# A change to a kernel

A Trainium2 kernel in raw Bass. Each change is traced through the code before it is run; then its result is given, and at the end why.

## The inputs

From the reference program:

~~~python
kernel_name = 'mk_seq_postln_d1_jaxref_r4_56b29e'
~~~

The reference program's inputs, by name, type and shape:

~~~text
L0_attn_x: float32 [8, 1024, 256]
L0_attn_mask: int32 [2, 512]
L0_attn_Wq: float32 [256, 256]
L0_attn_Wk: float32 [256, 256]
L0_attn_Wv: float32 [256, 256]
L0_attn_gq: float32 [16]
L0_attn_bq: float32 [16]
L0_attn_gk: float32 [16]
L0_attn_bk: float32 [16]
L0_attn_Wo: float32 [256, 256]
L0_attn_bo: float32 [256]
L0_ffn_wqkv: float32 [2, 256, 1536]
L0_ffn_q_scale: float32 [2, 64]
L0_ffn_k_scale: float32 [2, 64]
L0_ffn_wo: float32 [2, 512, 256]
L0_ffn_ln_g: float32 [2, 256]
L0_ffn_ln_b: float32 [2, 256]
L0_ffn_w1: float32 [2, 256, 1364]
L0_ffn_b1: float32 [2, 1364]
L0_ffn_w2: float32 [2, 682, 256]
L0_ffn_b2: float32 [2, 256]
~~~

## The kernel

This version passes the check below. Parts that the changes do not touch are left out, as marked.

~~~python
from contextlib import ExitStack
import concourse.bass as bass
from concourse import mybir
F32 = mybir.dt.float32
F32R = mybir.dt.float32r
BF16 = mybir.dt.bfloat16
ALU = mybir.AluOpType
ACT = mybir.ActivationFunctionType
AX = mybir.AxisListType
P = 128
BANK = 512
EPS = 1e-5
LEAD = P
def wait_alone(eng, sem, value, spare):
    eng.wait_ge(sem, value)
    eng.sem_inc(spare, 1)
def causal_attention(nc, x, w_qkv, w_out, ln_g, ln_b, b_out, ident_in, mask_in, x_mid):
    B, L, E = x.shape
    TILES = L // P
    KC = E // P
    D = 16
    GROUPS = 4
    HG = 4
    GW = 3 * HG * D
    QW = HG * D
    CH = BANK // P
    CHUNKS = TILES // CH
    UNITS = CHUNKS * HG * CH
    BLOCKS = CHUNKS * HG
    TCH = sum(-(-(i + 1) // CH) for i in range(TILES)) * HG
    NT = 3
    assert TCH % NT == 0
    with ExitStack() as ctx:
        def sb(name, shape, dt):
            return ctx.enter_context(nc.sbuf_tensor(name, shape, dt))
        def ps(name, shape, dt=F32):
            return ctx.enter_context(nc.psum_tensor(name, shape, dt))
        def sem(name):
            return ctx.enter_context(nc.semaphore(name))
# ... lines 40 to 53 left out
        qk = sb("a_qk", [P, 2, TILES * HG, D], F32)
# ... lines 55 to 62 left out
        NP = 2
# ... lines 64 to 75 left out
        S = [ps(f"a_S{i}", [P, 2 * BANK]) for i in range(2)]
        T = [ps(f"a_T{i}", [P, BANK]) for i in range(NT)]
        O = ps("a_O", [P, BANK])
# ... lines 79 to 112 left out
        pv_done = sem("a_pv_done")
# ... lines 114 to 126 left out
        spare = sem("a_spare")
        def v_at(tile, off):
            return v_st[:, tile, :].rearrange("p (h n) -> p h n", h=HG)[:, :, off:off + D]
# ... lines 130 to 136 left out
        def _(sp):
# ... lines 138 to 153 left out
            with sp.Fori(0, B) as b:
# ... lines 155 to 157 left out
                sp.dma_start(x_mid[0, bass.ds(LEAD + b * (L + 1) + 1, L), :].rearrange("(t p) e -> p t e", p=P),
                             xb[:, :, :]).then_inc(d_y, 16)
                wait_alone(sp, d_y, b * 16 + 16, spare)
            for s in range(3):
                sp.wait_ge(d_z[s], 3 * 16)
# ... lines 163 to 187 left out
        def _(pe):
            pe.wait_ge(w_ready, 2 * KC + 4)
            with pe.Fori(0, B) as b:
# ... lines 191 to 198 left out
                with pe.Fori(0, GROUPS) as g:
# ... lines 200 to 230 left out
                    def scores(q):
                        c, j, ii = unit[q]
                        i, r, p = c * CH + ii, j % 2, j // 2
                        w = (i + 1) * P
                        if q == 0:
                            pe.wait_ge(pt_act, n * 4 + 4)
                            pe.wait_ge(pt_dve, n * 4 + 4)
                            pe.wait_ge(v_hi_done, n * 4 + 4)
                            pe.wait_ge(v_lo_done, n * 4 + 4)
                        if q >= 2:
                            pe.wait_ge(exp_done, n * UNITS + q)
                        out = S[q % 2]
                        for k0 in range(0, w, BANK):
                            k1 = min(w, k0 + BANK)
                            pe.matmul(out[:, k0:k1], qT[64 * r:64 * r + 64, p, i * P:(i + 1) * P],
                                      kT[64 * r:64 * r + 64, p, k0:k1], start=True, stop=(k1 < w))
                        pe.matmul(out[:, i * P:w], ident_b[:, :], mask_b[:, :], start=False, stop=True,
                                  ).then_inc(s_done, 1)
                    def turn(q):
                        pe.wait_ge(prob_ok, n * UNITS + q + 1)
                        for z in range(first_tch[q], first_tch[q + 1]):
                            _, k0, k1 = tch[z]
                            if z >= NT:
                                pe.wait_ge(tlo_done, n * TCH + z - NT + 2)
                            for kt in range(k0, k1):
                                t = pe.transpose(T[z % NT][:, (kt - k0) * P:(kt - k0 + 1) * P],
                                                 prob[:, q % NP, kt * P:(kt + 1) * P], ident[:, :])
                            t.then_inc(t_done, 1)
                    def mix(v):
                        c, j = v // HG, v % HG
                        pe.wait_ge(tlo_done, n * TCH + first_tch[CH * v + CH] + 1)
                        if j == 0 and c:
                            pe.wait_ge(olo_done, n * CHUNKS + c + 1)
                        for kt in range((c + 1) * CH):
                            off = max(0, kt - c * CH) * P
                            for a in (pT_hi[:, v % 2], pT_lo):
                                mm = pe.matmul(O[:, off:BANK], v_st[:, kt, j * P:(j + 1) * P], a[:, kt, off:BANK],
                                               start=(j == 0 and kt == 0 and a is not pT_lo),
                                               stop=(j == HG - 1 and kt == (c + 1) * CH - 1 and a is pT_lo))
                        mm.then_inc(pv_done, 1)
                    for q in range(UNITS + 3):
                        if q < UNITS:
# ... lines 273 to 287 left out
        def _(act):
            act.nop().then_inc(exp_done, 1)
            with act.Fori(0, B) as b:
                for m in range(TILES // 2):
                    act.wait_ge(xT_done, b * (TILES // 2) + m + 1)
                    act.activation(xT_hi[:, :, 2 * m * P:(2 * m + 2) * P],
                                   pX[m].rearrange("p (k n) -> p k n", k=KC), ACT.Copy).then_inc(xT_hi_done, 1)
                with act.Fori(0, GROUPS) as g:
                    n = b * GROUPS + g
                    for m in range(TILES // 2):
                        act.wait_ge(qkv_done, n * 4 + m + 1)
                        src = pX[m][:, 0:2 * GW].rearrange("p (i s h d) -> p i s h d", i=2, s=3, h=HG)
                        for s in range(2):
                            act.activation(qk[:, s, 2 * m * HG:(2 * m + 2) * HG, :].rearrange(
                                "p (i h) d -> p i (h d)", i=2), src[:, :, s].rearrange("p i h d -> p i (h d)"),
                                ACT.Copy).then_inc(qk_ready, 1)
                        for i in range(2):
                            t = act.activation(v_at(2 * m + i, 0), src[:, i, 2], ACT.Copy)
# ... lines 306 to 311 left out
                    act.activation(parts[:, 0, :, 0:2, :], qkc[:, 0].unsqueeze(2).broadcast_to([P, TILES * HG, 2, D]),
                                   ACT.Copy).then_inc(part_hi, 1)
                    act.activation(parts[:, 1, :, 0:4:2, :], qkc[:, 1].unsqueeze(2).broadcast_to([P, TILES * HG, 2, D]),
                                   ACT.Copy).then_inc(part_hi, 1)
                    for z in range(0, 8, 2):
                        s, p, c = z // 4, z // 2 % 2, z % 2
                        act.wait_ge(pt_done, n * 8 + z + 1)
                        act.activation((qT, kT)[s][:, p, c * BANK:(c + 1) * BANK], pR[z % 4][:, :],
                                       ACT.Copy).then_inc(pt_act, 1)
                    def expo(q):
                        c, j, ii = unit[q]
                        w = (c * CH + ii + 1) * P
                        act.wait_ge(max_done, n * UNITS + q + 1)
                        if q >= NP:
                            act.wait_ge(t_done, n * TCH + first_tch[q - NP + 1])
                        act.activation(prob[:, q % NP, 0:w], S[q % 2][:, 0:w], ACT.Exp, bias=stats[:, 0, q:q + 1],
                                       accum_out=stats[:, 1, q:q + 1]).then_inc(exp_done, 1)
                    def turned(q):
                        c, j, ii = unit[q]
                        v = q // CH
                        if v >= 2 and ii == 0:
                            act.wait_ge(pv_done, n * BLOCKS + v - 1)
                        for z in range(first_tch[q], first_tch[q + 1]):
                            _, k0, k1 = tch[z]
                            act.wait_ge(t_done, n * TCH + z + 1)
                            act.activation(pT_hi[:, v % 2, k0:k1, ii * P:(ii + 1) * P],
                                           T[z % NT][:, 0:(k1 - k0) * P].rearrange("p (k n) -> p k n", n=P),
                                           ACT.Copy).then_inc(thi_done, 1)
                    def taken(c):
                        act.wait_ge(pv_done, n * BLOCKS + (c + 1) * HG)
                        act.activation(oT_hi[:, bass.ds(g, 1), c * BANK:(c + 1) * BANK], O[:, :],
                                       ACT.Copy).then_inc(ohi_done, 1)
                    for q in range(UNITS + 4):
                        if q < UNITS:
# ... lines 346 to 353 left out
        def _(dve):
            count = [0]
            def chain(ins, base):
                count[0] += 1
                ins.then_inc(link, 1)
                dve.wait_ge(link, base + count[0])
# ... lines 360 to 381 left out
            LINKS = 4
            with dve.Fori(0, B) as b:
# ... lines 384 to 388 left out
                with dve.Fori(0, GROUPS) as g:
# ... lines 390 to 399 left out
                    dve.wait_ge(qk_ready, n * 8 + 8)
                    qk_m = qk[:, :, :, :].rearrange("p s m d -> p (s m) d")
                    cen_m = qkc[:, :, :, :].rearrange("p s m d -> p (s m) d")
                    M = 2 * TILES * HG
# ... lines 404 to 415 left out
                    for s in range(2):
                        t = dve.tensor_tensor(
                            qkc[:, s].rearrange("p (t h) d -> p t (h d)", h=HG),
                            qk[:, s].rearrange("p (t h) d -> p t (h d)", h=HG),
                            b_row[:, s].rearrange("p h d -> p (h d)").unsqueeze(1).broadcast_to([P, TILES, QW]), ALU.add)
                    t.then_inc(norm_done, 1)
# ... lines 422 to 435 left out
                    def maximum(q):
                        c, j, ii = unit[q]
                        w = (c * CH + ii + 1) * P
                        dve.wait_ge(s_done, n * UNITS + q + 1)
                        dve.tensor_reduce(stats[:, 0, q:q + 1], S[q % 2][:, 0:w], AX.X, ALU.max,
                                          negate=True).then_inc(max_done, 1)
                    def total(q):
                        dve.wait_ge(exp_done, n * UNITS + q + 2)
                        dve.reciprocal(stats[:, 2, q:q + 1], stats[:, 1, q:q + 1]).then_inc(rec_done, 1)
                    def turned(q):
                        c, j, ii = unit[q]
                        v = q // CH
                        if ii == 0 and v >= 1:
                            dve.wait_ge(pv_done, n * BLOCKS + v)
                        for z in range(first_tch[q], first_tch[q + 1]):
                            _, k0, k1 = tch[z]
                            dve.wait_ge(thi_done, n * TCH + z + 1)
                            dve.tensor_tensor(pT_lo[:, k0:k1, ii * P:(ii + 1) * P],
                                              T[z % NT][:, 0:(k1 - k0) * P].rearrange("p (k n) -> p k n", n=P),
                                              pT_hi[:, v % 2, k0:k1, ii * P:(ii + 1) * P].bitcast(F32),
                                              ALU.subtract).then_inc(tlo_done, 1)
                    def taken(c):
                        dve.wait_ge(ohi_done, n * CHUNKS + c + 1)
                        dve.tensor_tensor(oT_lo[:, bass.ds(g, 1), c * BANK:(c + 1) * BANK], O[:, :],
                                          oT_hi[:, bass.ds(g, 1), c * BANK:(c + 1) * BANK].bitcast(F32),
                                          ALU.subtract).then_inc(olo_done, 1)
# ... lines 462 to 478 left out
                for i in range(TILES):
                    if i == 0:
                        wait_alone(dve, bns_done, (b + 1) * TILES, spare)
                    dve.bn_aggr(mv[:, i, :], bn[:, i, :]).then_inc(agg_done, 1)
                dve.wait_ge(agg_done, (b + 1) * TILES)
# ... lines 484 to 490 left out
def local_layers(nc, xs, B, out, rot, rot_scale, w_qkv, w_out, ident_in, mask_in, ln_gb, w1, b1, w2, b2):
    LAYERS = 2
    L, E = out.shape[1], out.shape[2]
    H, D = 8, 64
    W = H * D
    KC = E // P
    OC = W // P
    TILES = L // P
    U = 4
    TURNS = TILES // U
    assert TURNS == 2
    TL = B * TILES
    NQ = B * TURNS
    HH = H // 2
    HID = w1.shape[3] // 2
    FT = -(-HID // P)
    FR = [min(P, HID - f * P) for f in range(FT)]
    GT = 4
    NG = L // P // GT
    with ExitStack() as ctx:
        def keep(name, shape, dt):
            return ctx.enter_context(nc.sbuf_tensor(name, shape, dt))
        def ps(name, shape, dt=F32):
            return ctx.enter_context(nc.psum_tensor(name, shape, dt))
        def sem(name):
            return ctx.enter_context(nc.semaphore(name))
# ... lines 517 to 540 left out
        F = [ps(f"l_F{i}", [P, BANK]) for i in range(3)]
        S = ps("l_S", [P, HH, 2 * P])
        T = ps("l_T", [P, 2, BANK])
        O = ps("l_O", [P, BANK])
        d_c = [sem(f"l_d_c{i}") for i in range(14)]
        const_ok = sem("l_const_ok")
        split = sem("l_split")
        phase = sem("l_phase")
        spare = sem("l_spare")
        place = ExitStack()
        xt = keep("l_xt", [P, U, E], F32)
        osb = keep("l_osb", [P, H, D], F32)
        def sb(name, shape, dt):
            return place.enter_context(nc.sbuf_tensor(name, shape, dt))
        h2 = sb("l_h2", [P, U, P], F32)
        hT_hi = sb("l_hT_hi", [P, KC, P], F32R)
        hT_lo = sb("l_hT_lo", [P, KC, P], F32R)
        qk = sb("l_qk", [P, 2, W], F32)
        sq = sb("l_sq", [P, 2 * H, D], F32)
        ss = sb("l_ss", [P, 2, 2 * H], F32)
        rn = sb("l_rn", [P, 2, 2 * H], F32)
        ta = sb("l_ta", [P, 2, H, D], F32)
        tb = sb("l_tb", [P, 2, H, D], F32)
        qd = sb("l_qd", [P, 2, H, 2, D], F32)
        q_st = sb("l_q_st", [P, H, P], F32R)
        mx = sb("l_mx", [P, 4, H], F32)
        prob = sb("l_prob", [P, H, 2, P], F32)
        pT_hi = sb("l_pT_hi", [P, 2, HH, 2, P], F32R)
        pT_lo = sb("l_pT_lo", [P, 2, HH, 2, P], F32R)
        oT_hi = sb("l_oT_hi", [P, OC, P], F32R)
        oT_lo = sb("l_oT_lo", [P, OC, P], F32R)
        yb = sb("l_yb", [P, 2, E], F32)
        d_x = [sem(f"l_d_x{i}") for i in range(U)]
        d_h = [sem(f"l_d_h{i}") for i in range(U)]
        d_y = [sem(f"l_d_y{i}") for i in range(2)]
        hT_done = sem("l_hT_done")
        hT_hi_ok = sem("l_hT_hi_ok")
        hT_lo_ok = sem("l_hT_lo_ok")
        proj_done = [sem(f"l_{n}_done") for n in "qkv"]
        copy_ok = [sem(f"l_{n}_copy_ok") for n in "qk"]
        sq_ok = [sem(f"l_{n}_sq_ok") for n in "qk"]
        sum_ok = [sem(f"l_{n}_sum_ok") for n in "qk"]
        ss_ok = [sem(f"l_{n}_ss_ok") for n in "qk"]
        rn_ok = [sem(f"l_{n}_rn_ok") for n in "qk"]
        vhi_ok = sem("l_vhi_ok")
        vlo_ok = sem("l_vlo_ok")
        q_terms = sem("l_q_terms")
        q_first = sem("l_q_first")
        qr_ok = sem("l_qr_ok")
        k_terms = sem("l_k_terms")
        k_rot = sem("l_k_rot")
        k_first = sem("l_k_first")
        kr_ok = sem("l_kr_ok")
        qkT_done = sem("l_qkT_done")
        st_hi_ok = sem("l_st_hi_ok")
# ... lines 596 to 603 left out
        pT_lo_ok = sem("l_pT_lo_ok")
        pv_done = sem("l_pv_done")
        osb_ok = sem("l_osb_ok")
        oT_done = sem("l_oT_done")
# ... lines 608 to 612 left out
        FZ = (F[0], F[1], F[2], F[1])
        FP = (F[1], F[2], F[0])
# ... lines 615 to 629 left out
        A = [F[0], T[:, 0, :]]
        G = [F[1], T[:, 1, :]]
        ZT = [S[:, :, :].rearrange("p h n -> p (h n)")[:, 0:BANK], S[:, :, :].rearrange("p h n -> p (h n)")[:, BANK:]]
        Y = [F[2], O]
# ... lines 634 to 653 left out
        ENGINES = 5
        def meet(eng, k):
            eng.drain().then_inc(phase, 1)
            wait_alone(eng, phase, ENGINES * k, spare)
        def next_tile(q, u):
            return bass.ds(q * U + u + 1, 1) if u < U - 1 else bass.ds(U - q * U, 1)
        block = ctx.enter_context(nc.Block())
        @block.sync
        def _(sp):
# ... lines 663 to 665 left out
            with sp.Fori(0, LAYERS) as l:
                SPLITS = 2 * (2 * KC + KC + 2)
# ... lines 668 to 673 left out
                for n, src in enumerate(parts):
                    if n:
                        sp.wait_ge(split, l * SPLITS + 2 * n)
                    src = src if len(src.shape) == 2 else src.rearrange("p a b -> p (a b)")
                    sp.dma_start(stage[:, 0:src.shape[1]], src).then_inc(d_c[7], 16)
                def load(r, v):
                    sp.dma_start(xt[:, v, :], xs[l, bass.ds(r + 1, P), :]).then_inc(d_x[v], 16)
                    sp.dma_start(h2[:, v, :], xs[l, bass.ds(r, P), P:E]).then_inc(d_h[v], 16)
                def store(r, c, v):
                    sp.wait_ge(y_ok, c + 2)
                    sp.dma_start(xs[2, bass.ds(r + 1, P), :], yb[:, v, :]).then_inc(d_y[v], 16)
                load(LEAD, 0)
                with sp.Fori(0, B) as b:
                    with sp.Fori(0, TURNS) as q:
                        m = (l * B + b) * TURNS + q
                        row = LEAD + b * (L + 1) + q * (U * P)
                        for u in range(U):
                            load(row + ((u + 1) * P if u < U - 1 else U * P + q), (u + 1) % U)
                            store(row + (u - 1) * P if u else row + q - (P + 1), U * m + l + u, u % 2)
                store(LEAD + B * (L + 1) - 1 - P, (l + 1) * TL + l, 0)
                wait_alone(sp, d_y[0], (l + 1) * (TL // 2 + 1) * 16 + 1, spare)
                wait_alone(sp, d_y[1], (l + 1) * (TL // 2) * 16 + 1, spare)
                meet(sp, 2 * l + 1)
                with sp.Fori(0, B) as b:
                    with sp.Fori(0, NG) as g:
# ... lines 699 to 705 left out
                        sp.dma_start(xs[1, bass.ds(r + 1, GT * P), :].rearrange("(t p) e -> p t e", p=P),
                                     my[:, :, :]).then_inc(d_my, 16)
                        wait_alone(sp, d_my, 16 * (m + 1), spare)
                meet(sp, 2 * l + 2)
            with sp.Fori(0, B) as b:
                with sp.Fori(0, NG) as g:
# ... lines 712 to 718 left out
                    sp.dma_start(out[b, bass.ds(g * (GT * P), GT * P), :].rearrange("(t p) e -> p t e", p=P),
                                 my[:, :, :]).then_inc(d_fo, 16)
                    wait_alone(sp, d_fo, 16 * (m + 1), spare)
        @block.gpsimd
        def _(pool):
            pool.memset(half[:, :], -0.5).then_inc(gch, 1)
            for t in (k_hi, k_lo):
                pool.memset(t[:, :, 1, :].bitcast(F32), 0.0).then_inc(const_ok, 1)
            for t in (v_hi, v_lo):
                pool.memset(t[:, 1, :, :].bitcast(F32), 0.0).then_inc(const_ok, 1)
            pool.memset(xt[:, :, :], 0.0).then_inc(const_ok, 1)
            pool.memset(osb[:, :, :], 0.0).then_inc(const_ok, 1)
            pool.wait_ge(gch, 1)
            with pool.Fori(0, LAYERS) as l:
                def front(f, tile, v):
                    wait_alone(pool, copy_ok[1], f + 1, spare)
                    k3 = qk[:, 1, :].rearrange("p (h d) -> p h d", h=H)
                    def row(z, a, c):
                        return tab[:, tile, z, a:c].broadcast_to([P, H, c - a])
                    pool.tensor_tensor(ta[:, 1], k3, row(2, 0, D), ALU.mult)
                    pool.tensor_tensor(tb[:, 1, :, 0:D // 2], k3[:, :, D // 2:D], row(3, 0, D // 2), ALU.mult)
                    pool.tensor_tensor(tb[:, 1, :, D // 2:D], k3[:, :, 0:D // 2], row(3, D // 2, D),
                                       ALU.mult).then_inc(k_terms, 1)
                    pool.wait_ge(k_terms, f + 1)
                    pool.tensor_tensor(ta[:, 1], ta[:, 1], tb[:, 1], ALU.add).then_inc(k_rot, 1)
                    pool.wait_ge(ss_ok[1], f + 1)
                    pool.tensor_tensor(rn[:, v, H:2 * H], ss[:, 1, H:2 * H], half[:, 0:H], ALU.pow).then_inc(rn_ok[1], 1)
                    pool.wait_ge(rn_ok[1], f + 1)
                    pool.wait_ge(k_rot, f + 1)
                    pool.tensor_tensor(qd[:, 1, :, 0, :], ta[:, 1],
                                       rn[:, v, H:2 * H].unsqueeze(2).broadcast_to([P, H, D]),
                                       ALU.mult).then_inc(k_first, 1)
                    pool.wait_ge(ss_ok[0], f + 1)
                    pool.tensor_tensor(rn[:, v, 0:H], ss[:, 1, 0:H], half[:, 0:H], ALU.pow).then_inc(rn_ok[0], 1)
                front(l * (TL + 1), slice(0, 1), 0)
                with pool.Fori(0, B) as b:
                    with pool.Fori(0, TURNS) as q:
                        m = (l * B + b) * TURNS + q
                        for u in range(U):
                            front(U * m + l + u + 1, next_tile(q, u), (u + 1) % 2)
                meet(pool, 2 * l + 1)
                with pool.Fori(0, B) as b:
# ... lines 761 to 780 left out
        def _(pe):
            pe.wait_ge(const_ok, 6 + 2)
            with pe.Fori(0, LAYERS) as l:
                wait_alone(pe, split, (l + 1) * 2 * (3 * KC + 2), spare)
                def turn_x(f, v, loads):
                    pe.wait_ge(d_x[v], 16 * loads)
                    pe.wait_ge(d_h[v], 16 * loads)
                    pe.transpose(T[:, 1, 0:P], xt[:, v, 0:P], ident[:, :])
                    pe.transpose(T[:, 1, P:2 * P], h2[:, v, :], ident[:, :]).then_inc(hT_done, 1)
                def project(f, s):
                    if s == 1:
                        pe.wait_ge(hT_lo_ok, f + 1)
                    elif s == 0:
                        pe.wait_ge(st_lo_ok, 4 * f + 1)
                    else:
                        pe.wait_ge(st_lo_ok, 4 * f + 2)
                    ops = [(a, w, k) for k in range(KC) for a, w in ((hT_hi, wq_hi), (hT_lo, wq_hi), (hT_hi, wq_lo))]
                    for z, (a, w, k) in enumerate(ops):
                        mm = pe.matmul(FP[s][:, :], a[:, k, :], w[:, k, s * W:(s + 1) * W],
                                       start=(z == 0), stop=(z == len(ops) - 1))
                    mm.then_inc(proj_done[s], 1)
                def stack(f, z):
                    s, hf = z // 2, z % 2
                    if z == 0:
                        pe.wait_ge(qr_ok, f + 1)
                        pe.wait_ge(vlo_ok, f + 1)
                    elif z == 1:
                        pe.wait_ge(sq_ok[0], f + 1)
                    elif z == 2:
                        pe.wait_ge(kr_ok, f + 1)
                        pe.wait_ge(sq_ok[1], f + 1)
                    else:
                        pe.wait_ge(st_lo_ok, 4 * f + 3)
                    for h in range(HH):
                        tr = pe.transpose(FZ[z][:, h * P:(h + 1) * P],
                                          qd[:, s, hf * HH + h, :, :].rearrange("p a d -> p (a d)"), ident[:, :])
                    tr.then_inc(qkT_done, 1)
                def scores(t, f, hf, mk):
                    pe.wait_ge(st_lo_ok, 4 * f + 4 + hf)
                    if hf:
                        pe.wait_ge(exp_ok, 2 * t + 1)
                    for h in range(HH):
                        hh = hf * HH + h
                        for z, kk in enumerate((k_hi, k_lo)):
                            pe.matmul(S[:, h, :], q_st[:, hh, :], kk[:, hh].rearrange("p a n -> p (a n)"),
                                      start=(z == 0), stop=False)
                        mm = pe.matmul(S[:, h, :], ident_b[:, :], mk.rearrange("p o a n -> p (o a n)"),
                                       start=False, stop=True)
                    mm.then_inc(s_done, 1)
                def turn_p(t, hf):
                    pe.wait_ge(exp_ok, 2 * t + hf + 1)
                    for c in range(2):
                        for z in range(4):
                            h, s = 2 * c + z // 2, z % 2
                            tr = pe.transpose(T[:, c, z * P:(z + 1) * P], prob[:, hf * HH + h, s, :], ident[:, :])
                        tr.then_inc(pT_done, 1)
                def mix(t, f, hf):
                    if hf == 0:
                        pe.wait_ge(y_ok, f + 2)
                        pe.wait_ge(vlo_ok, f + 2)
                    pe.wait_ge(pT_lo_ok, 4 * t + 2 * hf + 2)
                    for h in range(HH):
                        hh = hf * HH + h
                        ops = [(a, v, s) for s in range(2) for a, v in ((pT_hi, v_hi), (pT_hi, v_lo), (pT_lo, v_hi))]
                        for z, (a, v, s) in enumerate(ops):
                            mm = pe.matmul(O[:, hh * D:(hh + 1) * D], a[:, hf, h, s, :], v[:, s, hh, :],
                                           start=(z == 0), stop=(z == len(ops) - 1))
                    mm.then_inc(pv_done, 1)
                def turn_o(t):
                    pe.wait_ge(osb_ok, t + 1)
                    for k in range(OC):
                        tr = pe.transpose(T[:, 0, k * P:(k + 1) * P],
                                          osb[:, 2 * k:2 * k + 2, :].rearrange("p a d -> p (a d)"), ident[:, :])
                    tr.then_inc(oT_done, 1)
                def project_out(c):
                    pe.wait_ge(oT_lo_ok, c + 1)
                    ops = [(a, w, k) for k in range(OC) for a, w in ((oT_hi, wo_hi), (oT_lo, wo_hi), (oT_hi, wo_lo))]
                    for z, (a, w, k) in enumerate(ops):
                        mm = pe.matmul(O[:, 0:E], a[:, k, :], w[:, k, :], start=(z == 0), stop=(z == len(ops) - 1))
                    mm.then_inc(wo_done, 1)
                f = l * (TL + 1)
                turn_x(f, 0, l * (NQ + 1) + 1)
                for s in (1, 0):
                    project(f, s)
                for z in range(4):
                    stack(f, z)
                project(f, 2)
                with pe.Fori(0, B) as b:
                    with pe.Fori(0, TURNS) as q:
                        m = (l * B + b) * TURNS + q
                        for u in range(U):
                            t, f = U * m + u, U * m + l + u
                            turn_x(f + 1, (u + 1) % U, m + 1 if u < U - 1 else m + l + 2)
                            scores(t, f, 0, mask_b[:, bass.ds(q, 1)] if u == 0 else
                                   mask_b[:, 1:2] if u % 2 == 0 else mask_b[:, 2:3])
                            turn_o(t)
                            project(f + 1, 1)
                            project_out(f)
                            project(f + 1, 0)
                            turn_p(t, 0)
                            scores(t, f, 1, mask_b[:, bass.ds(q, 1)] if u == 0 else
                                   mask_b[:, 1:2] if u % 2 == 0 else mask_b[:, 2:3])
                            mix(t, f, 0)
                            stack(f + 1, 0)
                            stack(f + 1, 1)
                            turn_p(t, 1)
                            mix(t, f, 1)
                            stack(f + 1, 2)
                            stack(f + 1, 3)
                            project(f + 1, 2)
                turn_o((l + 1) * TL)
                project_out((l + 1) * TL + l)
                meet(pe, 2 * l + 1)
                with pe.Fori(0, B) as b:
                    with pe.Fori(0, NG) as g:
                        m = (l * B + b) * NG + g
                        pe.wait_ge(z_ok, m + 1)
                        for k in range(KC):
                            for t in range(GT):
                                tr = pe.transpose(ZT[k][:, t * P:(t + 1) * P], mz[:, t, k * P:(k + 1) * P], ident[:, :])
                            tr.then_inc(zT_done, 1)
                        pe.wait_ge(zlo_ok, m + 1)
                        for f in range(FT):
# ... lines 904 to 923 left out
                meet(pe, 2 * l + 2)
        @block.scalar
        def _(act):
            with act.Fori(0, LAYERS) as l:
                def x_hi(f):
                    act.wait_ge(hT_done, f + 1)
                    act.activation(hT_hi[:, :, :].rearrange("p k n -> p (k n)"), T[:, 1, 0:2 * P],
                                   ACT.Copy).then_inc(hT_hi_ok, 1)
                def o_hi(c):
                    act.wait_ge(oT_done, c + 1)
                    act.activation(oT_hi[:, :, :].rearrange("p k n -> p (k n)"), T[:, 0, :],
                                   ACT.Copy).then_inc(oT_hi_ok, 1)
                def copy(f, s):
                    act.wait_ge(proj_done[s], f + 1)
                    act.activation(qk[:, s, :], FP[s][:, :], ACT.Copy).then_inc(copy_ok[s], 1)
                def square(f, s):
                    act.wait_ge(proj_done[s], f + 1)
                    act.activation(sq[:, s * H:(s + 1) * H, :].rearrange("p h d -> p (h d)"), FP[s][:, :],
                                   ACT.Square).then_inc(sq_ok[s], 1)
                def expo(t, hf, v):
                    act.wait_ge(mx_ok, 2 * t + hf + 1)
                    for hh in range(hf * HH, (hf + 1) * HH):
                        e = act.activation(prob[:, hh].rearrange("p a n -> p (a n)"), S[:, hh % HH, :], ACT.Exp,
                                           bias=mx[:, 1, hh:hh + 1], scale=rn[:, v, hh:hh + 1],
                                           accum_out=mx[:, 2, hh:hh + 1])
                    e.then_inc(exp_ok, 1)
                def p_hi(t, hf):
                    for c in range(2):
                        act.wait_ge(pT_done, 4 * t + 2 * hf + c + 1)
                        act.activation(pT_hi[:, hf, 2 * c:2 * c + 2].rearrange("p h s n -> p (h s n)"),
                                       T[:, c, :], ACT.Copy).then_inc(pT_hi_ok, 1)
                def stack_hi(f, z, v):
                    s, hf = z // 2, z % 2
                    act.wait_ge(qkT_done, 4 * f + z + 1)
                    hs = slice(hf * HH, (hf + 1) * HH)
                    act.activation(q_st[:, hs, :] if s == 0 else k_hi[:, hs, v, :],
                                   FZ[z][:, :].rearrange("p (h n) -> p h n", h=HH), ACT.Copy).then_inc(st_hi_ok, 1)
                def values_hi(f, v):
                    act.wait_ge(proj_done[2], f + 1)
                    act.activation(v_hi[:, v].rearrange("p h d -> p (h d)"), F[0][:, :], ACT.Copy).then_inc(vhi_ok, 1)
                f = l * (TL + 1)
                x_hi(f)
                for s in (1, 0):
                    copy(f, s)
                    square(f, s)
                for z in range(4):
                    stack_hi(f, z, 0)
                values_hi(f, 0)
                with act.Fori(0, B) as b:
                    with act.Fori(0, TURNS) as q:
                        m = (l * B + b) * TURNS + q
                        for u in range(U):
                            t, f, v = U * m + u, U * m + l + u, (u + 1) % 2
                            x_hi(f + 1)
                            o_hi(f)
                            expo(t, 0, u % 2)
                            copy(f + 1, 1)
                            square(f + 1, 1)
                            p_hi(t, 0)
                            copy(f + 1, 0)
                            expo(t, 1, u % 2)
                            square(f + 1, 0)
                            stack_hi(f + 1, 0, v)
                            stack_hi(f + 1, 1, v)
                            p_hi(t, 1)
                            stack_hi(f + 1, 2, v)
                            stack_hi(f + 1, 3, v)
                            values_hi(f + 1, v)
                o_hi((l + 1) * TL + l)
                meet(act, 2 * l + 1)
                with act.Fori(0, B) as b:
                    with act.Fori(0, NG) as g:
                        m = (l * B + b) * NG + g
                        act.wait_ge(zT_ok, m * 2 + 2)
                        act.activation(zT_hi[:, :, :], zT[:, :, :], ACT.Copy).then_inc(zhi_ok, 1)
                        for f in range(FT):
                            r = FR[f]
                            act.wait_ge(ag_done, m * FT + f + 1)
                            act.activation(gel[0:r, f % 2, :], G[f % 2][0:r, :], ACT.Gelu,
                                           bias=b1_col[0:r, 1, f:f + 1]).then_inc(gel_ok, 1)
                            act.wait_ge(hid_ok, m * FT + f + 1)
                            act.activation(hid_hi[0:r, f, :], hid[0:r, f % 2, :], ACT.Copy).then_inc(hhi_ok, 1)
                        act.wait_ge(w2_done, (m + 1) * GT)
                meet(act, 2 * l + 2)
        @block.vector
        def _(dve):
# ... lines 1010 to 1017 left out
            with dve.Fori(0, LAYERS) as l:
                SPLITS = 2 * (3 * KC + 2)
# ... lines 1020 to 1025 left out
                HW = 3 * W // 2
# ... lines 1027 to 1031 left out
                for n, (hi, lo) in enumerate(dsts):
# ... lines 1033 to 1036 left out
                    dve.tensor_tensor(lo, stage[:, 0:w], hi.bitcast(F32), ALU.subtract).then_inc(split, 1)
                wait_alone(dve, split, (l + 1) * SPLITS, spare)
                def x_lo(f):
                    dve.wait_ge(hT_hi_ok, f + 1)
                    dve.tensor_tensor(hT_lo[:, :, :].rearrange("p k n -> p (k n)"), T[:, 1, 0:2 * P],
                                      hT_hi[:, :, :].rearrange("p k n -> p (k n)").bitcast(F32),
                                      ALU.subtract).then_inc(hT_lo_ok, 1)
                def o_lo(c):
                    dve.wait_ge(oT_hi_ok, c + 1)
                    dve.tensor_tensor(oT_lo[:, :, :].rearrange("p k n -> p (k n)"), T[:, 0, :],
                                      oT_hi[:, :, :].rearrange("p k n -> p (k n)").bitcast(F32),
                                      ALU.subtract).then_inc(oT_lo_ok, 1)
                def residual(c, v, w, stores):
                    dve.wait_ge(wo_done, c + 1)
                    dve.wait_ge(d_y[w], 16 * stores + 1)
                    dve.tensor_tensor(yb[:, w, :], O[:, 0:E], xt[:, v, :], ALU.add).then_inc(y_ok, 1)
                def norms(f, s):
                    hs = slice(s * H, (s + 1) * H)
                    dve.wait_ge(sq_ok[s], f + 1)
                    dve.tensor_reduce(ss[:, 0, hs], sq[:, hs, :], AX.X, ALU.add).then_inc(sum_ok[s], 1)
                    dve.wait_ge(sum_ok[s], f + 1)
                    dve.tensor_scalar(ss[:, 1, hs], ss[:, 0, hs], 1e-24, None, ALU.max).then_inc(ss_ok[s], 1)
                def rotate_q(f, tile):
                    wait_alone(dve, copy_ok[0], f + 1, spare)
                    q3 = qk[:, 0, :].rearrange("p (h d) -> p h d", h=H)
                    def row(z, a, c):
                        return tab[:, tile, z, a:c].broadcast_to([P, H, c - a])
                    dve.tensor_tensor(ta[:, 0], q3, row(0, 0, D), ALU.mult)
                    dve.tensor_tensor(tb[:, 0, :, 0:D // 2], q3[:, :, D // 2:D], row(1, 0, D // 2), ALU.mult)
                    dve.tensor_tensor(tb[:, 0, :, D // 2:D], q3[:, :, 0:D // 2], row(1, D // 2, D),
                                      ALU.mult).then_inc(q_terms, 1)
                    dve.wait_ge(q_terms, f + 1)
                    dve.tensor_tensor(qd[:, 0, :, 0, :], ta[:, 0], tb[:, 0], ALU.add).then_inc(q_first, 1)
                    dve.wait_ge(q_first, f + 1)
                    dve.tensor_copy(qd[:, 0, :, 1, :], qd[:, 0, :, 0, :]).then_inc(qr_ok, 1)
                def second_k(f):
                    dve.wait_ge(k_first, f + 1)
                    dve.tensor_copy(qd[:, 1, :, 1, :], qd[:, 1, :, 0, :]).then_inc(kr_ok, 1)
                def stack_lo(f, z, v):
                    s, hf = z // 2, z % 2
                    dve.wait_ge(st_hi_ok, 4 * f + z + 1)
                    src = FZ[z][:, :].rearrange("p (h n) -> p h n", h=HH)
                    hs = slice(hf * HH, (hf + 1) * HH)
                    if s == 0:
                        dve.tensor_tensor(q_st[D:P, hs, :], src[D:P], q_st[D:P, hs, :].bitcast(F32),
                                          ALU.subtract).then_inc(st_lo_ok, 1)
                    else:
                        dve.tensor_tensor(k_lo[:, hs, v, :], src, k_hi[:, hs, v, :].bitcast(F32),
                                          ALU.subtract).then_inc(st_lo_ok, 1)
                def values_lo(f, v):
                    dve.wait_ge(vhi_ok, f + 1)
                    dve.tensor_tensor(v_lo[:, v].rearrange("p h d -> p (h d)"), F[0][:, :],
                                      v_hi[:, v].rearrange("p h d -> p (h d)").bitcast(F32),
                                      ALU.subtract).then_inc(vlo_ok, 1)
                def maximum(t, f, hf, v):
                    hs = slice(hf * HH, (hf + 1) * HH)
                    dve.wait_ge(s_done, 2 * t + hf + 1)
                    dve.tensor_reduce(mx[:, 0, hs], S[:, :, :], AX.X, ALU.max, negate=True).then_inc(m_ok, 1)
                    dve.wait_ge(rn_ok[0], f + 1)
                    dve.wait_ge(m_ok, 2 * t + hf + 1)
                    dve.tensor_tensor(mx[:, 1, hs], mx[:, 0, hs], rn[:, v, hs], ALU.mult).then_inc(mx_ok, 1)
                def p_lo(t, hf):
                    for c in range(2):
                        dve.wait_ge(pT_hi_ok, 4 * t + 2 * hf + c + 1)
                        dve.tensor_tensor(pT_lo[:, hf, 2 * c:2 * c + 2].rearrange("p h s n -> p (h s n)"), T[:, c, :],
                                          pT_hi[:, hf, 2 * c:2 * c + 2].rearrange("p h s n -> p (h s n)").bitcast(F32),
                                          ALU.subtract).then_inc(pT_lo_ok, 1)
                def normalise(t):
                    dve.wait_ge(exp_ok, 2 * t + 2)
                    dve.reciprocal(mx[:, 3, :], mx[:, 2, :]).then_inc(ri_ok, 1)
                    dve.wait_ge(ri_ok, t + 1)
                    dve.wait_ge(pv_done, 2 * t + 2)
                    dve.tensor_tensor(osb[:, :, :], O[:, :].rearrange("p (h d) -> p h d", h=H),
                                      mx[:, 3, :].unsqueeze(2).broadcast_to([P, H, D]), ALU.mult).then_inc(osb_ok, 1)
                f = l * (TL + 1)
                x_lo(f)
                for s in (1, 0):
                    norms(f, s)
                rotate_q(f, slice(0, 1))
                stack_lo(f, 0, 0)
                stack_lo(f, 1, 0)
                second_k(f)
                stack_lo(f, 2, 0)
                stack_lo(f, 3, 0)
                values_lo(f, 0)
                with dve.Fori(0, B) as b:
                    with dve.Fori(0, TURNS) as q:
                        m = (l * B + b) * TURNS + q
                        for u in range(U):
                            t, f, v = U * m + u, U * m + l + u, (u + 1) % 2
                            x_lo(f + 1)
                            maximum(t, f, 0, u % 2)
                            o_lo(f)
                            residual(f, (u - 1) % U, u % 2, 2 * m + (u // 2) + (l if u % 2 == 0 else 0))
                            norms(f + 1, 1)
                            p_lo(t, 0)
                            maximum(t, f, 1, u % 2)
                            rotate_q(f + 1, next_tile(q, u))
                            norms(f + 1, 0)
                            stack_lo(f + 1, 0, v)
                            stack_lo(f + 1, 1, v)
                            p_lo(t, 1)
                            second_k(f + 1)
                            stack_lo(f + 1, 2, v)
                            stack_lo(f + 1, 3, v)
                            normalise(t)
                            values_lo(f + 1, v)
                o_lo((l + 1) * TL + l)
                residual((l + 1) * TL + l, U - 1, 0, (l + 1) * TL // 2 + l)
                meet(dve, 2 * l + 1)
                with dve.Fori(0, B) as b:
                    with dve.Fori(0, NG) as g:
                        m = (l * B + b) * NG + g
                        dve.wait_ge(d_mx, 16 * (m + 1))
                        dve.wait_ge(d_mh, 16 * (m + 1))
# ... lines 1152 to 1154 left out
                        st.then_inc(bn_ok, 1)
                        wait_alone(dve, bn_ok, 2 * m + 1, spare)
                        for t in range(GT):
                            st = dve.bn_aggr(mmv[:, t, :], mbn[:, t].rearrange("p a s -> p (a s)"))
# ... lines 1159 to 1189 left out
            with dve.Fori(0, B) as b:
                with dve.Fori(0, NG) as g:
# ... lines 1192 to 1198 left out
                    st.then_inc(f_bn, 1)
                    wait_alone(dve, f_bn, 2 * m + 1, spare)
                    for t in range(GT):
                        st = dve.bn_aggr(mmv[:, t, :], mbn[:, t, 0, :])
# ... lines 1203 to 1209 left out
def build(nc, h, out):
    B, L, E = h["x"].shape
    xs = nc.dram_tensor("states", (3, LEAD + B * (L + 1) + P + 1, E), F32, kind="Internal").ap()
    causal_attention(nc, h["x"], h["w_qkv"], h["w_out"], h["ln_g"], h["ln_b"], h["b_out"], h["ident"], h["mask"], xs)
    local_layers(nc, xs, B, out, h["rot"], h["rot_scale"], h["lw_qkv"], h["lw_out"], h["ident"], h["lmask"],
                 h["ln_gb"], h["w1"], h["b1"], h["w2"], h["b2"])
# ... lines 1216 to 1273 left out
def kernel(**inputs):
# ... lines 1275 to 1280 left out
    h = {k: nc.dram_tensor(k, t.shape, F32, kind="ExternalInput").ap() for k, t in a.items()}
    B, L, E = a["x"].shape
    out = nc.dram_tensor("out", (B, L, E), F32, kind="ExternalOutput").ap()
# ... lines 1284 to 1287 left out
~~~

## The check

Each version is built for the chip and then run in the instruction-level simulator with its race detector on. The run must end, and the outputs must be finite and agree with the reference within bounds. A version can fail by a data race, a semaphore race, a deadlock, NaN or inf, wrong values, a read of memory that it has not written, or a refusal by the build. The simulator fills memory that was never written with NaN and refuses most reads of bytes that still belong to an earlier tile. The race detector takes semaphore waits and drains, with what follows from them, as order. Queue order serves between TensorE's matmuls and transposes, except in the row-tile case below; on another engine it does not order a compute instruction's write after an earlier compute instruction's read, whatever the distance. It also counts as data races, when nothing orders them, two engines on one PSUM bank and 32-partition quadrant, reads included; two matmuls from different row tiles of one tiling mode into one bank and quadrant; and two Pool instructions in which different Q7 cores both read or both write the same 16 partitions, the cores being counted from each operand's start partition. A wait on an engine's compute instruction covers its earlier compute instructions. Most reads of SBUF or PSUM bytes last written under another tensor's name are refused, padding included.

## Change 1, to the kernel above

~~~diff
--- before.py
+++ after.py
@@ -555,7 +555,7 @@
         h2 = sb("l_h2", [P, U, P], F32)
         hT_hi = sb("l_hT_hi", [P, KC, P], F32R)
         hT_lo = sb("l_hT_lo", [P, KC, P], F32R)
-        qk = sb("l_qk", [P, 2, W], F32)
+        kc = sb("l_kc", [P, W], F32)
         sq = sb("l_sq", [P, 2 * H, D], F32)
         ss = sb("l_ss", [P, 2, 2 * H], F32)
         rn = sb("l_rn", [P, 2, 2 * H], F32)
@@ -577,7 +577,7 @@
         hT_hi_ok = sem("l_hT_hi_ok")
         hT_lo_ok = sem("l_hT_lo_ok")
         proj_done = [sem(f"l_{n}_done") for n in "qkv"]
-        copy_ok = [sem(f"l_{n}_copy_ok") for n in "qk"]
+        kc_ok = sem("l_kc_ok")
         sq_ok = [sem(f"l_{n}_sq_ok") for n in "qk"]
         sum_ok = [sem(f"l_{n}_sum_ok") for n in "qk"]
         ss_ok = [sem(f"l_{n}_ss_ok") for n in "qk"]
@@ -731,8 +731,8 @@
             pool.wait_ge(gch, 1)
             with pool.Fori(0, LAYERS) as l:
                 def front(f, tile, v):
-                    wait_alone(pool, copy_ok[1], f + 1, spare)
-                    k3 = qk[:, 1, :].rearrange("p (h d) -> p h d", h=H)
+                    wait_alone(pool, kc_ok, f + 1, spare)
+                    k3 = kc[:, :].rearrange("p (h d) -> p h d", h=H)
                     def row(z, a, c):
                         return tab[:, tile, z, a:c].broadcast_to([P, H, c - a])
                     pool.tensor_tensor(ta[:, 1], k3, row(2, 0, D), ALU.mult)
@@ -871,23 +871,23 @@
                         for u in range(U):
                             t, f = U * m + u, U * m + l + u
                             turn_x(f + 1, (u + 1) % U, m + 1 if u < U - 1 else m + l + 2)
+                            turn_o(t)
                             scores(t, f, 0, mask_b[:, bass.ds(q, 1)] if u == 0 else
                                    mask_b[:, 1:2] if u % 2 == 0 else mask_b[:, 2:3])
-                            turn_o(t)
                             project(f + 1, 1)
+                            project(f + 1, 0)
                             project_out(f)
-                            project(f + 1, 0)
                             turn_p(t, 0)
                             scores(t, f, 1, mask_b[:, bass.ds(q, 1)] if u == 0 else
                                    mask_b[:, 1:2] if u % 2 == 0 else mask_b[:, 2:3])
-                            mix(t, f, 0)
                             stack(f + 1, 0)
                             stack(f + 1, 1)
+                            mix(t, f, 0)
                             turn_p(t, 1)
-                            mix(t, f, 1)
                             stack(f + 1, 2)
                             stack(f + 1, 3)
                             project(f + 1, 2)
+                            mix(t, f, 1)
                 turn_o((l + 1) * TL)
                 project_out((l + 1) * TL + l)
                 meet(pe, 2 * l + 1)
@@ -933,9 +933,12 @@
                     act.wait_ge(oT_done, c + 1)
                     act.activation(oT_hi[:, :, :].rearrange("p k n -> p (k n)"), T[:, 0, :],
                                    ACT.Copy).then_inc(oT_hi_ok, 1)
-                def copy(f, s):
-                    act.wait_ge(proj_done[s], f + 1)
-                    act.activation(qk[:, s, :], FP[s][:, :], ACT.Copy).then_inc(copy_ok[s], 1)
+                def copy_k(f):
+                    act.wait_ge(proj_done[1], f + 1)
+                    act.activation(kc[:, :], FP[1][:, :], ACT.Copy).then_inc(kc_ok, 1)
+                def second(f, s):
+                    act.wait_ge((q_first, k_first)[s], f + 1)
+                    act.activation(qd[:, s, :, 1, :], qd[:, s, :, 0, :], ACT.Copy).then_inc((qr_ok, kr_ok)[s], 1)
                 def square(f, s):
                     act.wait_ge(proj_done[s], f + 1)
                     act.activation(sq[:, s * H:(s + 1) * H, :].rearrange("p h d -> p (h d)"), FP[s][:, :],
@@ -963,10 +966,12 @@
                     act.activation(v_hi[:, v].rearrange("p h d -> p (h d)"), F[0][:, :], ACT.Copy).then_inc(vhi_ok, 1)
                 f = l * (TL + 1)
                 x_hi(f)
+                copy_k(f)
                 for s in (1, 0):
-                    copy(f, s)
                     square(f, s)
                 for z in range(4):
+                    if z % 2 == 0:
+                        second(f, z // 2)
                     stack_hi(f, z, 0)
                 values_hi(f, 0)
                 with act.Fori(0, B) as b:
@@ -976,18 +981,20 @@
                             t, f, v = U * m + u, U * m + l + u, (u + 1) % 2
                             x_hi(f + 1)
                             o_hi(f)
+                            copy_k(f + 1)
                             expo(t, 0, u % 2)
-                            copy(f + 1, 1)
                             square(f + 1, 1)
+                            square(f + 1, 0)
+                            second(f + 1, 0)
                             p_hi(t, 0)
-                            copy(f + 1, 0)
-                            expo(t, 1, u % 2)
-                            square(f + 1, 0)
                             stack_hi(f + 1, 0, v)
                             stack_hi(f + 1, 1, v)
+                            expo(t, 1, u % 2)
+                            second(f + 1, 1)
                             p_hi(t, 1)
                             stack_hi(f + 1, 2, v)
                             stack_hi(f + 1, 3, v)
+                            act.wait_ge(pv_done, 2 * t + 2)
                             values_hi(f + 1, v)
                 o_hi((l + 1) * TL + l)
                 meet(act, 2 * l + 1)
@@ -1057,8 +1064,8 @@
                     dve.wait_ge(sum_ok[s], f + 1)
                     dve.tensor_scalar(ss[:, 1, hs], ss[:, 0, hs], 1e-24, None, ALU.max).then_inc(ss_ok[s], 1)
                 def rotate_q(f, tile):
-                    wait_alone(dve, copy_ok[0], f + 1, spare)
-                    q3 = qk[:, 0, :].rearrange("p (h d) -> p h d", h=H)
+                    wait_alone(dve, proj_done[0], f + 1, spare)
+                    q3 = F[1][:, :].rearrange("p (h d) -> p h d", h=H)
                     def row(z, a, c):
                         return tab[:, tile, z, a:c].broadcast_to([P, H, c - a])
                     dve.tensor_tensor(ta[:, 0], q3, row(0, 0, D), ALU.mult)
@@ -1067,11 +1074,6 @@
                                       ALU.mult).then_inc(q_terms, 1)
                     dve.wait_ge(q_terms, f + 1)
                     dve.tensor_tensor(qd[:, 0, :, 0, :], ta[:, 0], tb[:, 0], ALU.add).then_inc(q_first, 1)
-                    dve.wait_ge(q_first, f + 1)
-                    dve.tensor_copy(qd[:, 0, :, 1, :], qd[:, 0, :, 0, :]).then_inc(qr_ok, 1)
-                def second_k(f):
-                    dve.wait_ge(k_first, f + 1)
-                    dve.tensor_copy(qd[:, 1, :, 1, :], qd[:, 1, :, 0, :]).then_inc(kr_ok, 1)
                 def stack_lo(f, z, v):
                     s, hf = z // 2, z % 2
                     dve.wait_ge(st_hi_ok, 4 * f + z + 1)
@@ -1115,7 +1117,6 @@
                 rotate_q(f, slice(0, 1))
                 stack_lo(f, 0, 0)
                 stack_lo(f, 1, 0)
-                second_k(f)
                 stack_lo(f, 2, 0)
                 stack_lo(f, 3, 0)
                 values_lo(f, 0)
@@ -1125,18 +1126,17 @@
                         for u in range(U):
                             t, f, v = U * m + u, U * m + l + u, (u + 1) % 2
                             x_lo(f + 1)
+                            o_lo(f)
                             maximum(t, f, 0, u % 2)
-                            o_lo(f)
+                            rotate_q(f + 1, next_tile(q, u))
                             residual(f, (u - 1) % U, u % 2, 2 * m + (u // 2) + (l if u % 2 == 0 else 0))
                             norms(f + 1, 1)
                             p_lo(t, 0)
                             maximum(t, f, 1, u % 2)
-                            rotate_q(f + 1, next_tile(q, u))
-                            norms(f + 1, 0)
                             stack_lo(f + 1, 0, v)
                             stack_lo(f + 1, 1, v)
+                            norms(f + 1, 0)
                             p_lo(t, 1)
-                            second_k(f + 1)
                             stack_lo(f + 1, 2, v)
                             stack_lo(f + 1, 3, v)
                             normalise(t)
~~~

### Trace

1. The diff, hunk by hunk.
 - `qk` [P, 2, W] becomes `kc` [P, W]; the q half has no SBUF copy.
 - `copy_ok` (two semaphores) becomes `kc_ok`.
 - Pool `front` waits on `kc_ok` and reads `kc`.
 - PE loop: `turn_o` before `scores(…, 0)`; `project(f + 1, 0)` before `project_out(f)`; stacks 0 and 1 before `mix(t, f, 0)`; `mix(t, f, 1)` last.
 - ACT: `copy` becomes `copy_k` (reads FP[1]); `second` replaces DVE copies inside `qd` and increments `qr_ok`/`kr_ok`.
 - ACT prologue: `copy_k`, squares, `second` before stacks 0 and 2.
 - ACT loop: reordered, plus `act.wait_ge(pv_done, 2 * t + 2)` before `values_hi`.
 - DVE `rotate_q`: waits on `proj_done[0]`, reads PSUM F[1] directly; the duplicate copies go.
 - DVE prologue and loop: `second_k` goes, `o_lo` moves up, `rotate_q` moves before `residual`, `norms(f + 1, 0)` moves after stacks 0 and 1.
 Parts of kernel and layout_local are left out; initial semaphore credits sit there and are not guessed beyond what the unchanged waits use.

2. Names and operands. `FP = (F[1], F[2], F[0])`, so projection 0 (q) lands in F[1] and projection 1 (k) in F[2]. `copy_k` reads F[2] and writes `kc` [128, 512] before `kc_ok`, and Pool waits for it. `rotate_q` reads F[1], the q projection, after `proj_done[0]`. Each multiply has one PSUM input and the SBUF table, within the Trainium skill's limit of one PSUM tensor input for VectorE. The `second` copies are SBUF to SBUF on ACT. Legal, and written before read.

3. Is `kc` rewritten while Pool still reads it? For f+1, `copy_k` waits on `proj_done[1]`. PE reaches that after `stack(f, 2)`, which waits on `kr_ok`, from `second(f, 1)`, which waits on `k_first`, issued after Pool's `k_rot` wait. The earlier multiplies are covered by `k_terms`. Closed by `pe.wait_ge(kr_ok, f + 1)`.

4. Who touches F[1] now? PE writes it in `project(f, 0)`, and in `stack` for z = 1 and z = 3. ACT reads it in `square(f, 0)`. DVE reads it in `rotate_q`, new. F[1] is one whole bank, 512 fp32, on all four quadrants. In the old code ACT alone read the q projection (`copy` and `square`), so a DVE reader of that bank beside ACT is new. The Trainium skill's PSUM page says two engines on one bank and quadrant at once collide, reads against reads included. Question: what orders `square(f + 1, 0)` with the three multiplies of `rotate_q(f + 1)`?

5. Prologue, l = 0, f = 0. ACT: `x_hi`, `copy_k`, `square(0, 1)`, `square(0, 0)`, which increments `sq_ok[0]`. DVE: `x_lo`, `norms(0, 1)`, `norms(0, 0)`, `rotate_q(0)`. `norms(0, 0)` holds `dve.wait_ge(sq_ok[0], 1)` before the rotation, so the square has finished reading F[1]. Ordered here.

6. First loop trip, l = b = q = u = 0: t = 0, f = 0. ACT: `x_hi(1)`, `o_hi(0)`, `copy_k(1)`, `expo(0, 0, 0)` after `mx_ok >= 1`, `square(1, 1)`, `square(1, 0)` after `proj_done[0] >= 2`, then `second(1, 0)` after `q_first >= 2`.
 DVE: `x_lo(1)`, `o_lo(0)`, `maximum(0, 0, 0, 0)` giving `mx_ok` = 1, then `rotate_q(1)` after `proj_done[0] >= 2`. `norms(1, 0)`, DVE's only wait on `sq_ok[0] >= 2`, stands far below, after `stack_lo(1, 1, 1)`.
 Does `square(1, 0)` wait on anything DVE does in the rotation? Its last DVE wait is `mx_ok >= 1`, before the rotation. Does the rotation wait on the square? Its only foreign wait is `proj_done[0]`, from PE.

7. Could PE carry the order? `project(1, 0)` waits on `st_lo_ok`, with `hT_lo_ok` ahead of it; all concern work preceding the projection. Its increment releases both readers. After it, `stack(1, 0)` waits on `qr_ok` and `stack(1, 1)` on `sq_ok[0]`: those protect the later write of F[1] from both readers, not the readers from each other. `second(1, 0)` follows both the square in ACT's queue and the `q_first` wait, but orders neither against the other. So ACT and DVE read one bank and quadrants unordered.

8. A middle trip, u = 2, t = 2, f = 2: ACT `square(3, 0)` and DVE `rotate_q(3)` both start from `proj_done[0] >= 4`. The last trip of a layer has the same form. Every loop trip repeats it; the exponentials before the square shift timing but are not a wait for the rotation.

9. Other moves, for a hang. PE's first trip: `turn_x`, `turn_o`, `scores` 0, both projections, `project_out`. DVE's rotation needs only the projection, and `residual` follows on `wo_done`. `turn_p(0, 0)` and `scores` 1 need `exp_ok`, given by ACT before its squares. `stack(1, 0)` needs `qr_ok`; `second(1, 0)` stands before `p_hi(0, 0)` and needs only the rotation. ACT then does `p_hi`, `stack_hi` 0 and 1, and `expo(0, 1)` after `maximum` 1, which DVE reaches before `stack_lo`. `mix` 0 then needs `p_lo(0, 0)`, already issued. No cycle.

10. Do the late mixes lose data? `mix(t, f, 1)` reads both slots of `v_hi` and `v_lo`, and `values_hi(f + 1)` would overwrite one. The new `act.wait_ge(pv_done, 2 * t + 2)` closes it for `v_hi`, and `vhi_ok` carries it to `v_lo`. T before `turn_p(t, 1)` is still guarded by `mix(t, f, 0)` and its `pT_lo_ok` wait. `q_st` heads 4 to 7 are rewritten after `stack(f + 1, 1)`, which PE issues after `scores(…, 1)`; matmuls complete in program order.

11. Weighing. Values look right and no hang appears. The fault is the unordered pair on F[1]: ACT `square(f + 1, 0)` and DVE `rotate_q(f + 1)`, from the first loop trip on. The check counts two reading engines on one bank and quadrant as a data race, and no chain of waits separates them. The forecast is a data race, a PSUM bank conflict.

Verdict before the run: it fails with a data race (chance of passing: 4 in 100).

### Result

The version failed with a data race.

~~~text
PsumBankConflict: PSUM bank conflict (core 0): DVE READ(l_F1) and the earlier Activation READ(l_F1) both use PSUM bank 1, partitions 0-31, and nothing orders them: the earlier instruction is Activation instruction #3452 and engine DVE is only synchronized with Activation instructions through #3445.
Prior Instruction I-4227 : ACT Activation wait:S[l_q_done]>=R[Activation_tmp_4205] out=[dt.float32@l_sq_set:[[1024, 128], [1, 512]]] in=[dt.float32@l_F1_set:[[512, 128], [1, 512]], 0, 1, 0] func=ActivationFunctionType.Square  update:S[l_q_sq_ok]++1
Current Instruction I-4794 : DVE TensorTensor out=[dt.float32@l_ta_set:[[1024, 128], [1, 512]]] in=[dt.float32@l_F1_set:[[512, 128], [1, 512]], dt.float32@l_tab_set:R[DVE_tmp_4803][[2048, 128], [0, 8], [1, 64]]] op=AluOpType.mult 
~~~

## Trying a fix

Step 6 names this fault: prior I-4227 is ACT's `square` on `l_F1`, current I-4794 is DVE's first multiply in `rotate_q`. DVE is synchronized only through Activation #3445, short of #3452. The rotation must wait for `sq_ok[0]`, which ACT raises after that read.

~~~diff
--- before.py
+++ after.py
@@ -1065,5 +1065,5 @@
                     dve.tensor_scalar(ss[:, 1, hs], ss[:, 0, hs], 1e-24, None, ALU.max).then_inc(ss_ok[s], 1)
                 def rotate_q(f, tile):
-                    wait_alone(dve, proj_done[0], f + 1, spare)
+                    wait_alone(dve, sq_ok[0], f + 1, spare)
                     q3 = F[1][:, :].rearrange("p (h d) -> p h d", h=H)
                     def row(z, a, c):
~~~

`square(f, 0)` waits on `proj_done[0]`, so its increment of `sq_ok[0]` carries both PE's write and ACT's read to the rotation. The square needs only `maximum` 0 from DVE in that trip, already issued, and `second` follows it, so no cycle appears. Dropping DVE's `q_first` wait leaves reuse of `ta` and `tb` ordered through `qr_ok`, the stacks and `stack_lo`. A hidden fault in the reordered loop remains the main risk, a modest one. Chance of passing: 88 in 100.

The patched version passed the check.

The run confirms that one changed wait removes the race and that the reordered loop ends with agreeing outputs; the patched version was not run on a chip. The patch cures the fault and keeps the change's direct PSUM read; in the loop the rotation can no longer start before ACT's `expo(t, 0)` and both squares. In the forecast, "needs only `maximum` 0" is false: PE's projections also stand behind `x_lo(f + 1)` through `hT_lo_ok`. DVE issues that before the rotation too, so no cycle follows.

## Why change 1 failed

The deciding rule is the check's: two engines on one PSUM bank and 32-partition quadrant, reads included, need an order between them. A shared wait on the matmul that filled the bank releases both readers and supplies none.

In the passing kernel the rotation read `qk` in SBUF after `copy_ok[0]`, so ACT alone read the q projection in F[1].

A chip would be harmed if the reads overlap: the Trainium skill's PSUM page reports ScalarE-read with VectorE-read raising `PSUM_COLLISION`, with mostly wrong data. This pair on a chip: not run.

The trace in hindsight. Steps 6 and 7 decided it: both readers start from `proj_done[0]`, and in the loop DVE waits on `sq_ok[0]` only after the rotation.

Step 4 is false in "a DVE reader of that bank beside ACT is new": with `FZ = (F[0], F[1], F[2], F[1])`, `stack_lo` already read F[1] for z = 1 and 3 after ACT's `stack_hi`, ordered by `st_hi_ok`. New is a DVE read of the q projection there.

Step 5's prologue order holds in the failing version. Steps 9 and 10, no cycle and no lost slot, fit the patched version, which keeps those moves and alters only the rotation's wait; the failing run itself does not show them. Initial semaphore credits lie in left-out lines.

To carry over. When a change drops an SBUF copy and lets a second engine read a PSUM bank directly, look for an order between the two readers on that bank and quadrant, by one wait or by a chain through another engine; a shared wait on the matmul that wrote the bank does not order them. If one reader is then made to wait for the other, check every place where the queues issue them, the prologue included, for a cycle.
